# A change to a kernel

A Trainium2 kernel in Tile. Each change is traced through the code before it is run; then its result is given, and at the end why.

## The inputs

From the reference program:

~~~python
kernel_name = 'mk_perceiver_d2_seqx_r4_8e91da'
~~~

The reference program's inputs, by name, type and shape:

~~~text
x: float32 [32, 64, 256]
ctx_1024: float32 [32, 1601, 256]
mask_BxS2_ik0: int32 [32, 1601]
L0_xattn_wq: float32 [256, 256]
L0_xattn_bq: float32 [256]
L0_xattn_wk: float32 [256, 256]
L0_xattn_bk: float32 [256]
L0_xattn_wv: float32 [256, 256]
L0_xattn_bv: float32 [256]
L0_xattn_wo: float32 [256, 256]
L0_xattn_bo: float32 [256]
L0_attn_basis_q: float32 [32, 256]
L0_attn_phase_q: float32 [256, 32]
L0_attn_amp_q: float32 [256, 32]
L0_attn_basis_k: float32 [32, 256]
L0_attn_phase_k: float32 [256, 32]
L0_attn_amp_k: float32 [256, 32]
L0_attn_basis_v: float32 [32, 256]
L0_attn_phase_v: float32 [256, 32]
L0_attn_amp_v: float32 [256, 32]
L0_attn_basis_o: float32 [32, 256]
L0_attn_phase_o: float32 [256, 32]
L0_attn_amp_o: float32 [256, 32]
L0_ffn_Wg: float32 [256, 1]
L0_ffn_Wq: float32 [256, 256]
L0_ffn_Wk: float32 [256, 256]
L0_ffn_Wv: float32 [256, 256]
L0_ffn_Wo: float32 [256, 256]
L1_xattn_q_w: float32 [256, 256]
L1_xattn_q_b: float32 [256]
L1_xattn_k_w: float32 [256, 256]
L1_xattn_k_b: float32 [256]
L1_xattn_v_w: float32 [256, 256]
L1_xattn_v_b: float32 [256]
L1_attn_ln_gamma: float32 [256]
L1_attn_ln_beta: float32 [256]
L1_attn_w_qkv: float32 [256, 3072]
L1_attn_w_out: float32 [1024, 256]
L1_attn_log_temp: float32 [1]
L1_ffn_Wq: float32 [256, 512]
L1_ffn_bq: float32 [512]
L1_ffn_bn_gamma: float32 [64]
L1_ffn_bn_beta: float32 [64]
L1_ffn_sub_key0: float32 [32, 32]
L1_ffn_sub_key1: float32 [32, 32]
L1_ffn_expert_down: float32 [256, 256]
L1_ffn_expert_up: float32 [256, 256]
~~~

## The kernel

This version passes the check below. Parts that the changes do not touch are left out, as marked.

~~~python
import math
from contextlib import ExitStack
import concourse.bass as bass
import concourse.tile as tile
from concourse import bass_isa, mybir
from concourse._compat import with_exitstack
from concourse.masks import make_identity
F32 = mybir.dt.float32
F32R = mybir.dt.float32r
BF16 = mybir.dt.bfloat16
I32 = mybir.dt.int32
AF = mybir.ActivationFunctionType
ALU = mybir.AluOpType
AX = mybir.AxisListType
PSUM = bass.MemoryType.PSUM
DRAM = bass.MemoryType.DRAM
P = 128
NB, NQ, D = 32, 64, 256
NT = NB * NQ // P
NTOK = NB * NQ
NG = NB // 4
NK = 1601
NCH = (NK + P - 1) // P
NKP = NCH * P
NKE = NK + 1
KEYGROUPS = [(0, 3), (3, 3), (6, 3), (9, 2), (11, 2)]
KG = 3 * P
NATGROUPS = [(0, 401), (401, 400), (801, 400), (1201, 400)]
PARTS = (0, 0, 0, 1, 1, 2)
QPARTS = (0, 1, 2, 0, 1, 0)
NH = 32
INNER = 1024
MAGIC = 12582912.0
NEG = -1.0e30
def drain(steps):
    while True:
        try:
            next(steps)
        except StopIteration as end:
            return end.value
class Kernel:
    def __init__(self, ctx, tc, ins, out):
# ... lines 43 to 45 left out
        self.const = ctx.enter_context(tc.tile_pool(name="const", bufs=1))
        self.X = self.const.tile([P, NT, D], F32, tag="X", name="X")
        self.ident = self.const.tile([P, P], F32, tag="ident", name="ident")
        make_identity(nc, self.ident)
        self.identb = self.const.tile([P, P], BF16, tag="identb", name="identb")
        nc.vector.tensor_copy(self.identb, self.ident)
        self.mhalf = self.const.tile([P, 64], F32, tag="mhalf", name="mhalf")
        nc.gpsimd.memset(self.mhalf, -0.5)
        self.sc = ctx.enter_context(tc.tile_pool(name="sa1_sc", bufs=1))
        keep = ctx.enter_context(tc.tile_pool(name="keep", bufs=1, space=DRAM))
        self.hd = keep.tile([P, NT, D], F32, tag="hd", name="hd")
        self.wid = keep.tile([2, P, 3 * INNER], BF16, tag="wid", name="wid")
        self.wod = keep.tile([P, 8, D], BF16, tag="wod", name="wod")
        self.mh = self.const.tile([P, NT], F32, tag="mh", name="mh")
    def evac(self, dst, src):
        self.flip ^= 1
        if self.flip:
            self.nc.scalar.copy(dst, src)
        else:
            self.nc.vector.tensor_copy(dst, src)
    def load_natural(self, dst, src):
        self.nc.sync.dma_start(dst, src.rearrange("(n p) m -> p n m", p=P))
    def load_cols(self, pool, src, n, name):
        t = pool.tile([P, n], F32, tag=name, name=name)
        with self.nc.allow_non_contiguous_dma(reason="a bias, once"):
            self.nc.sync.dma_start(t, src.rearrange("(n p) -> p n", p=P))
        return t
    def load_row(self, pool, src, n, name):
        t = pool.tile([P, n], F32, tag=name, name=name)
        self.nc.sync.dma_start(t, src.unsqueeze(0).to_broadcast([P, n]))
        return t
    def load_weight(self, pool, name):
        w = pool.tile([P, 2, D], F32, tag=name, name=name)
        self.load_natural(w, self.ins[name])
        return w
    def load_weight_T(self, pool, ps, name):
        raw = pool.tile([P, 2, D], F32, tag="wraw", name=f"raw_{name}", bufs=2)
        self.load_natural(raw, self.ins[name])
        w = pool.tile([P, 2, D], F32, tag=name, name=name)
        for ic in range(2):
            tp = ps.tile([P, 512], F32, tag="mm", name=f"tp_{name}_{ic}")
            for oc in range(2):
                self.nc.tensor.transpose(
                    tp[:, oc * P : (oc + 1) * P], raw[:, oc, ic * P : (ic + 1) * P], self.ident
                )
            self.evac(w[:, ic, :], tp[:, :D])
        return w
    def inv_sqrt(self, pool, var, eps, name):
        nc = self.nc
        shape = list(var.shape)
        v = pool.tile(shape, F32, tag="isq_v", name=f"{name}_v")
        y = pool.tile(shape, F32, tag="isq_y", name=f"{name}_y")
        t = pool.tile(shape, F32, tag="isq_t", name=f"{name}_t")
# ... lines 99 to 106 left out
    def norm_stats(self, pool, src, name):
        nc = self.nc
        st = pool.tile([P, NT, 6], F32, tag="ln_st", name=f"{name}_st")
        mv = pool.tile([P, NT, 2], F32, tag="ln_mv", name=f"{name}_mv")
        for t in range(NT):
            nc.vector.bn_stats(st[:, t, :], src[:, t, :])
            nc.vector.bn_aggr(mv[:, t, :], st[:, t, :])
        return mv, self.inv_sqrt(pool, mv[:, :, 1], 1e-5, name)
    def layernorm_T(self, pool, ps, dst, name):
        nc = self.nc
        mv, rstd = self.norm_stats(pool, self.X, name)
        for g in range(4):
            xn = pool.tile([P, 4, D], F32, tag="ln_xn", name=f"{name}_xn{g}", bufs=2)
# ... lines 120 to 125 left out
            for cc in range(2):
                tp = ps.tile([P, 512], F32, tag="mm", name=f"{name}_tp{g}_{cc}")
# ... lines 128 to 132 left out
    def project(self, ps, w, xT, col, n, name):
        t = ps.tile([P, 512], F32, tag="mm", name=name)
        for cc in range(2):
            self.nc.tensor.matmul(
                t[:, :n], w[:, cc, col : col + P], xT[:, cc, :], start=(cc == 0), stop=(cc == 1)
            )
        return t
    def power(self, pool, v, name):
        nc = self.nc
        shape = list(v.shape)
        y = pool.tile(shape, F32, tag="rq_y", name=f"{name}_y")
        t = pool.tile(shape, F32, tag="rq_t", name=f"{name}_t")
        nc.gpsimd.tensor_tensor(y, v, self.mhalf[:, : shape[1]], ALU.pow)
        nc.gpsimd.tensor_tensor(t, y, y, ALU.mult)
        nc.gpsimd.tensor_tensor(t, t, v, ALU.mult)
        nc.gpsimd.tensor_scalar(t, t, -0.5, 1.5, ALU.mult, ALU.add)
        nc.gpsimd.tensor_tensor(y, y, t, ALU.mult)
        return y
    def rsqrt(self, pool, var, eps, name):
        v = pool.tile(list(var.shape), F32, tag="rq_v", name=f"{name}_v")
        self.nc.gpsimd.tensor_scalar(v, var, eps, None, ALU.add)
        return self.power(pool, v, name)
    def split_fp32r(self, pool, src, name, tag):
        nc = self.nc
        hi = pool.tile(list(src.shape), F32R, tag=f"{tag}_hi", name=f"{name}_hi")
        lo = pool.tile(list(src.shape), F32R, tag=f"{tag}_lo", name=f"{name}_lo")
        nc.vector.tensor_copy(hi, src)
        nc.vector.tensor_tensor(lo, src, hi.bitcast(F32), ALU.subtract)
        return hi, lo
    def cosine(self, pool, dst, ph, name, tags):
# ... lines 163 to 167 left out
        n = pool.tile(shape, F32, tag=tags[0], name=f"{name}_n")
        r = pool.tile(shape, F32, tag=tags[1], name=f"{name}_r")
# ... lines 170 to 177 left out
    WNAMES = (
# ... lines 179 to 181 left out
    def load_x(self, t, n):
        xin = self.ins["x"].rearrange("b q d -> (b q) d").rearrange("(t p) d -> p t d", p=P)
        self.nc.sync.dma_start(self.X[:, t : t + n, :], xin[:, t : t + n, :])
    def biases(self, wp, n, which):
        b = self.WNAMES[n][3]
        got = []
        for x in which:
            full = self.ins[b % x if n else b + x]
            if x == "v":
                got.append(self.load_row(wp, full, D, f"b{x}{n}"))
            else:
                got.append(self.load_cols(wp, full, 2, f"b{x}{n}"))
        return got
    def stream_setup(self, wp, bg, bank):
# ... lines 196 to 201 left out
        self.wT = wp.tile([P, D], F32, tag="wT", name="wT")
        self.woT = wp.tile([NH, D], F32, tag="woT", name="woT")
        self.basT = wp.tile([P, 2, P], F32, tag="basT", name="basT")
        ph = bg.tile([P, 2, 4 * NH], F32, tag="kz", name="ph")
        am = bg.tile([P, 2, 4 * NH], F32, tag="pT", name="am")
        bas = bg.tile([P, D], F32, tag="kT", name="bas")
# ... lines 208 to 215 left out
        self.own = wp.tile([P, 8], F32, tag="own", name="own")
# ... lines 217 to 219 left out
        self.blk = wp.tile([P, P], F32, tag="blk", name="blk")
# ... lines 221 to 223 left out
        self.blkb = wp.tile([P, P], BF16, tag="blkb", name="blkb")
        nc.vector.tensor_copy(self.blkb, self.blk)
        yield
        self.eye = wp.tile([P, NQ], F32, tag="eye", name="eye")
        nc.vector.tensor_tensor(self.eye, self.ident[:, :64], self.ident[:, 64:], ALU.add)
        tri = bg.tile([P, P], F32, tag="oT", name="tri")
# ... lines 230 to 234 left out
        self.tri = wp.tile([P, NQ], F32, tag="tri", name="tri64")
# ... lines 236 to 238 left out
        self.v2 = wp.tile([P, 4, 8, 32], F32, tag="v2", name="v2")
        nc.gpsimd.memset(self.v2, 0.0)
        nc.gpsimd.memset(self.v2[:, :, :, 16:17], 1.0)
        w = bg.tile([P, 2, 4 * NH], F32, tag="e", name="w_holo")
# ... lines 243 to 266 left out
        for c0 in (0, half):
            n = min(half, NK - c0)
            mi = bg.tile([NB, half], I32, tag="kz", name=f"mi{c0}")
# ... lines 270 to 272 left out
            mf = bg.tile([NB, half], BF16, tag="pT", name=f"mf{c0}")
# ... lines 274 to 276 left out
    def temperature(self):
        nc, sc = self.nc, self.sc
        lt = sc.tile([P, 1], F32, tag="lt", name="sa1_lt")
# ... lines 280 to 284 left out
        tr = sc.tile([P, 1], F32, tag="tr", name="sa1_tr")
        tg = sc.tile([P, 1], F32, tag="tg", name="sa1_tg")
# ... lines 287 to 295 left out
    def affine_grids(self, bg):
        nc = self.nc
        self.gb = []
        for i, x in enumerate(("gamma", "beta")):
# ... lines 300 to 305 left out
            m = self.sc.tile([P, 1], F32, tag="gb_m", name=f"sa1_{x}_m")
# ... lines 307 to 309 left out
            t = bg.tile([P, D], F32, tag="sp", name=f"sa1_{x}_t")
# ... lines 311 to 315 left out
    def weight_pieces(self, which):
        if which == "L1_attn_w_qkv":
            return [
                (self.ins[which][i * P : (i + 1) * P, c : c + 256], self.wid[i, :, c : c + 256])
                for i in range(2) for c in range(0, 3 * INNER, 256)
            ]
        return [
            (
                self.ins[which][i * P : (i + 1) * P, :], self.wod[:, i, :]
            )
            for i in range(8)
        ]
    def weight_max(self, bg, which, got):
        nc = self.nc
        for i, (src, _) in enumerate(self.weight_pieces(which)):
            shape = [P] + list(src.shape)[1:]
            w = bg.tile(shape, F32, tag="sp", name=f"{which}_a{i}")
# ... lines 333 to 340 left out
    def weight_grid(self, which, got):
        m = self.all_max(self.sc, got, f"{which}_am")
        yield
        yield
        self.wscale[which] = yield from self.grid_steps(self.sc, m, f"{which}_g")
        yield
    def weight_round(self, bg, which):
        nc = self.nc
        for i, (src, dst) in enumerate(self.weight_pieces(which)):
            shape = [P] + list(src.shape)[1:]
            w = bg.tile(shape, F32, tag="sp", name=f"{which}_b{i}")
# ... lines 352 to 354 left out
            r = bg.tile(shape, BF16, tag="spr", name=f"{which}_r{i}")
# ... lines 356 to 361 left out
    def twice_normed(self, small, bg, t):
        nc = self.nc
        h = bg.tile([P, D], F32, tag="sp", name=f"sa1_h{t}")
        for i, src in enumerate((self.X[:, t, :], h)):
            name = f"sa1_n{i}_{t}"
            st = small.tile([P, 2, 6], F32, tag="st", name=f"{name}_st")
            mv = small.tile([P, 2, 2], F32, tag="mv", name=f"{name}_mv")
# ... lines 369 to 383 left out
    def stream(self):
        nc, tc, ins = self.nc, self.tc, self.ins
        with ExitStack() as ctx:
            def pool(tag, bufs=1, **kw):
                return ctx.enter_context(tc.tile_pool(name=f"st_{tag}", bufs=bufs, **kw))
# ... lines 389 to 405 left out
            self.rows = dram.tile([NB, 3, NKP], BF16, tag="rows", name="rows")
            self.wscale = {}
            acc = ps_a.tile([P, 8, NQ], F32, tag="acc", name="acc")
            nc.vector.memset(acc, 0.0)
            def layer(b):
                return b // NB
            def nrows(b):
                return (96, 98) if layer(b) == 0 else (97, 99)
            banks = [0, 0]
            def bank(name):
                banks[0] += 1
                banks[1] ^= 1
                return ps_m.tile([P, 512], F32, tag=f"mm{banks[1]}", name=name)
            def normed(g, name):
                x = self.X[:, 2 * g : 2 * g + 2, :]
                st = small.tile([P, 2, 6], F32, tag="st", name=f"{name}_st{g}")
                mv = small.tile([P, 2, 2], F32, tag="mv", name=f"{name}_mv{g}")
# ... lines 423 to 428 left out
                xn = bg.tile([P, 2, D], F32, tag="xn", name=f"{name}_xn{g}")
# ... lines 430 to 442 left out
                xT = bg.tile([P, 2, 2 * P], F32, tag="xT", name=f"{name}_xT{g}")
# ... lines 444 to 446 left out
            def project(dst, w, xT, name):
                t = bank(name).rearrange("p (c n) -> p c n", c=2)
                for oc in range(2):
                    for cc in range(2):
                        nc.tensor.matmul(
                            t[:, oc, :], w[:, cc, oc * P : (oc + 1) * P], xT[:, cc, :],
                            start=(cc == 0), stop=(cc == 1),
                        )
                return t
            qsts = {}
            def queries(n, g):
# ... lines 458 to 462 left out
                qf = bg.tile([P, 2, 2 * P], F32, tag="qf", name=f"{name}_qf{g}")
# ... lines 464 to 469 left out
                qs = bg.tile([P, 3, 2, 2 * P], BF16, tag="e", name=f"{name}_qs{g}")
# ... lines 471 to 476 left out
                qd = dq.tile([3, D, 2 * P], BF16, tag="qd", name=f"{name}_qd{g}")
# ... lines 478 to 480 left out
                q = kq.tile([P, 16, 2 * P], BF16, tag="qst", name=f"{name}_qst{g}")
# ... lines 482 to 492 left out
            def heads_out(raw, name, f=""):
# ... lines 494 to 499 left out
                rs = small.tile([P, 16], F32, tag="rs", name=f"{name}_rc")
                nc.vector.reciprocal(rs, tp[:, :, 16])
                o = bg.tile([P, 16, 16], F32, tag=f + "o", name=f"{name}_o")
# ... lines 503 to 507 left out
            def flipped(o, name, f=""):
                tp = bank(f"{name}_oT").rearrange("p (c n) -> p c n", n=P)
                for c in range(2):
                    nc.tensor.transpose(tp[:, c, :], o[:, c * P : (c + 1) * P], self.ident)
                oT = bg.tile([P, 2, P], F32, tag=f + "oT", name=f"{name}_oTs")
                nc.scalar.copy(oT, tp[:, :2, :])
                yield
                return oT
            def finish(n, t):
                name = f"xa{n}_{t}"
                raw = bg.tile([P, 8, NQ], F32, tag="fraw", name=f"{name}_raw")
# ... lines 519 to 537 left out
            def attention(g, name, qT, kT, mask, out):
                def own_keys(t, c):
                    kz = bg.tile([P, 2, 8, NQ], F32, tag="kz", name=f"{name}_kz{g}_{t}_{c}")
                    for b in range(2):
                        nc.gpsimd.tensor_tensor(
                            kz[:, b],
                            kT[:, c, (2 * t + b) * NQ : (2 * t + b + 1) * NQ]
                            .unsqueeze(1).to_broadcast([P, 8, NQ]),
                            self.own.unsqueeze(2).to_broadcast([P, 8, NQ]), ALU.mult,
                        )
                        yield
                    return kz
                for t in range(2):
                    e = bg.tile([P, 2, 8, NQ], F32, tag="e", name=f"{name}_e{g}_{t}")
                    kz = yield from own_keys(t, 0)
                    for c in range(2):
                        sp = bank(f"{name}_s{g}_{t}_{c}").rearrange("p (h k) -> p h k", k=NQ)
                        if mask is not None:
                            nc.tensor.matmul(
                                sp, self.blkb,
                                mask[:, t, :].unsqueeze(1).to_broadcast([P, 8, NQ]),
                                start=True, stop=False,
                            )
# ... lines 561 to 567 left out
                        mx = small.tile([P, 8], F32, tag="mx8", name=f"{name}_mx{g}_{t}_{c}")
                        nc.vector.tensor_reduce(mx, sp, AX.X, ALU.max)
                        nc.vector.tensor_tensor(
                            e[:, c], sp, mx.unsqueeze(2).to_broadcast([P, 8, NQ]), ALU.subtract
                        )
                        yield
# ... lines 574 to 577 left out
                    pT = bg.tile([P, 8, P], F32, tag="pT", name=f"{name}_pT{g}_{t}")
# ... lines 579 to 599 left out
                    raw = bg.tile([P, 8, NQ], F32, tag="kz", name=f"{name}_raw{g}_{t}")
# ... lines 601 to 620 left out
            def self0(g):
# ... lines 622 to 628 left out
                rT = bg.tile([3 * NH, 2 * P], F32, tag="oT", name=f"sa0_rT{g}")
# ... lines 630 to 637 left out
                qT = bg.tile([P, 2, 2 * P], F32, tag="qf", name=f"sa0_qT{g}")
# ... lines 639 to 646 left out
                kT = bg.tile([P, 2, 2 * P], F32, tag="kT", name=f"sa0_kT{g}")
# ... lines 648 to 651 left out
                def out(t, oT):
# ... lines 653 to 658 left out
                    ro = bg.tile([NH, P], F32, tag="ro", name=f"sa0_rs{g}_{t}")
# ... lines 660 to 667 left out
            def ffn0(g):
# ... lines 669 to 676 left out
                def two(tag):
                    return small.tile([P, 2], F32, tag=f"ff_{tag}", name=f"ff0_{tag}{g}")
                def wide(tag, dt=F32):
                    return bg.tile([P, 2, NQ], dt, tag=f"ff_{tag}", name=f"ff0_{tag}{g}")
# ... lines 681 to 700 left out
                own, rank = two("own"), two("rank")
                eye2 = self.eye.unsqueeze(1).to_broadcast([P, 2, NQ])
                nc.vector.tensor_tensor(dg, row, eye2, ALU.mult)
                nc.vector.tensor_reduce(own, dg, AX.X, ALU.add)
                yield
                ob = own.unsqueeze(2).to_broadcast([P, 2, NQ])
                nc.vector.tensor_tensor(dg, row, ob, ALU.is_equal)
                nc.vector.tensor_tensor(
                    dg, dg, self.tri.unsqueeze(1).to_broadcast([P, 2, NQ]), ALU.mult
                )
                yield
# ... lines 712 to 726 left out
                qT = bg.tile([P, 2, 2 * P], F32, tag="qf", name=f"ff0_qT{g}")
# ... lines 728 to 730 left out
                kT = bg.tile([P, 2, 2 * P], F32, tag="kT", name=f"ff0_kT{g}")
# ... lines 732 to 736 left out
                def out(t, oT):
                    ao = bank(f"ff0_ao{g}_{t}")
                    for c in range(2):
                        nc.tensor.matmul(
                            ao[:, :D], oT[:, c, :], self.wff[3][:, c, :],
                            start=(c == 0), stop=(c == 1),
                        )
                    x = self.X[:, 2 * g + t, :]
                    nc.vector.scalar_tensor_tensor(
                        x, ao[:, :D], gsel[:, t : t + 1], x, ALU.mult, ALU.add
                    )
                    yield
                yield from attention(g, "ff0", qT, kT, mask, out)
            def load(b, g):
                c0, n = KEYGROUPS[g]
                raw = inp.tile([P, 2, KG], F32, tag="raw", name=f"raw{b}_{g}")
                nc.sync.dma_start(
                    raw[:, :, : n * P],
                    ins["ctx_1024"][b % NB, :, c0 * P : (c0 + n) * P].rearrange(
                        "(c p) n -> p c n", p=P
                    ),
                )
                return raw
            def split(b, g, raw):
                n = KEYGROUPS[g][1] * P
                hi = inp.tile([P, 2, KG], F32R, tag="chi", name=f"chi{b}_{g}")
                lo = inp.tile([P, 2, KG], F32R, tag="clo", name=f"clo{b}_{g}")
                nc.vector.tensor_copy(hi[:, :, :n], raw[:, :, :n])
                nc.gpsimd.tensor_tensor(
                    lo[:, :, :n], raw[:, :, :n], hi[:, :, :n].bitcast(F32), ALU.subtract
                )
                return hi, lo
            kds, vs, ksts = {}, {}, {}
            seq = [(b, g) for b in range(2 * NB) for g in range(len(KEYGROUPS))]
            def weight(n, x):
                raw = inp.tile([P, 2, D], F32, tag="raw", name=f"wraw{n}_{x}")
                self.load_natural(raw, ins[self.WNAMES[n][x]])
                return raw
            def cut(raw, n, x):
                return self.split_fp32r(wp, raw, f"w{n}_{x}", f"w{x}")
            def projections():
# ... lines 778 to 782 left out
                for i, (b, g) in enumerate(seq):
                    c0, n = KEYGROUPS[g]
                    k0 = c0 * P
                    m = min(n * P, NKE - k0)
                    if b % NB == 0 and g == 0:
                        parts[i + 1] = split(*seq[i + 1], raws.pop(i + 1))
                        if b == 0:
# ... lines 790 to 793 left out
                    if g == 0:
                        kds[b] = dkv.tile([3, D, NKP], BF16, tag="kd", name=f"kd{b}")
                        vs[b] = []
                    v = vp_.tile(
# ... lines 798 to 801 left out
                    if i + 2 < len(seq):
                        raws[i + 2] = load(*seq[i + 2])
                    if i + 1 < len(seq) and i + 1 in raws:
                        parts[i + 1] = split(*seq[i + 1], raws.pop(i + 1))
                    hi, lo = parts.pop(i)
                    ks = work.tile([P, 3, 2, KG], BF16, tag="ks", name=f"ks{b}_{g}")
                    r = work.tile([P, 2, KG], F32, tag="kr", name=f"kr{b}_{g}", bufs=1)
# ... lines 809 to 854 left out
            PER_BATCH = sum(
                12 * max(min(n * P, NKE - c0 * P), P) + 6 * D * n for c0, n in KEYGROUPS
            )
            def fetch(u):
                b, q4 = divmod(u, 4)
                first, NA = (1, 98) if layer(b) == 0 else (0, 99)
                k = kp_.tile([P, 4, NKE], BF16, tag="kst", name=f"kst{u}")
# ... lines 862 to 868 left out
                nc.sync.dma_start(
                    k[96:NA, :, :NK],
                    self.rows[b % NB, first:, :NK].unsqueeze(1).to_broadcast([NA - 96, 4, NK]),
                )
                ksts[u] = k
            def tokens(u):
                b, q4 = divmod(u, 4)
                return qsts[b // 4], 4 * q4, slice((b % 4) * NQ, (b % 4 + 1) * NQ)
            def maxima(u):
                q, h0, tok = tokens(u)
                k = ksts[u]
                NR, NA = nrows(u // 4)
                mx = small.tile([P, 2, 4], F32, tag="mx", name=f"mx{u}")
                mm = small.tile([P, 2, 3], BF16, tag="mm", name=f"mm{u}")
                nc.gpsimd.memset(mm[:, :, 0:1], 1.0)
                for p in range(2):
                    for g, (k0, n) in enumerate(NATGROUPS):
                        sp = ps_n.tile([P, 512], F32, tag="sp", name=f"sp{u}_{p}_{g}")
# ... lines 887 to 893 left out
                neg = small.tile([P, 2], F32, tag="neg", name=f"neg{u}")
# ... lines 895 to 898 left out
                rp = ps_t.tile([P, 512], F32, tag="tp", name=f"rp{u}")
# ... lines 900 to 909 left out
            def probabilities(u, i):
                q, h0, tok = tokens(u)
                k = ksts[u]
                NA = nrows(u // 4)[1]
                two = min(2, NCH - 2 * i)
                m = min(P, NK - 2 * i * P)
                sp = ps_t.tile([P, 2, 4, NQ], F32, tag="tp", name=f"tp{u}_{i}")
# ... lines 917 to 923 left out
                e = pt.tile([P, 2, 4, NQ], F32, tag="e", name=f"e{u}_{i}")
                nc.scalar.activation(e[:m, :two], sp[:m, :two], AF.Exp)
                return e
            def weighted(u, i, e):
                b, q4 = divmod(u, 4)
                slot = 2 * q4 + b % 2
                v = vs[b]
                for c in range(2 * i, min(2 * i + 2, NCH)):
                    m = min(P, NK - c * P)
                    for h in range(4):
                        nc.tensor.matmul(
                            acc[32 * h : 32 * h + 17, slot, :], v[c][:m, 4 * q4 + h, :],
                            e[:m, c - 2 * i, h, :], start=(c == 0), stop=(c == NCH - 1),
                        )
            NU = 2 * NB * 4
            proj = projections()
            made = [0]
            def keys_values(target, slack=0.0):
                while made[0] < target * PER_BATCH and (
                    banks[0] < 2 or made[0] < (target - slack) * PER_BATCH
                ):
                    got = next(proj, None)
                    if got is None:
                        return
                    made[0] += got
            ends, spare, groups, current = [], [], [], []
            def prepare():
                yield from self.affine_grids(bg)
                for which, n in (("L1_attn_w_qkv", 24), ("L1_attn_w_out", 8)):
                    got = self.sc.tile([P, n], F32, tag=f"wm{n}", name=f"{which}_m")
                    yield from self.weight_max(bg, which, got)
                    yield from self.weight_grid(which, got)
                    yield from self.weight_round(bg, which)
                yield from self.temperature()
            def end_step():
                for queue in (ends, spare):
                    while queue:
# ... lines 961 to 964 left out
                        if n == 1:
                            spare.append((2, t, self.twice_normed(small, bg, t)))
                        elif n == 0 and t % 2 == 1:
                            g = t // 2
                            groups.append((128 + 16 * g - 2, self0(g)))
                            groups.append((128 + 16 * g - 1, ffn0(g)))
            def group_step():
                while current or groups:
                    if not current:
                        groups.sort(key=lambda x: x[0])
                        current.append(groups.pop(0)[1])
                    if next(current[0], True) is None:
                        return
                    current.pop()
# ... lines 979 to 981 left out
            self.wq = wp.tile([P, 2, D], F32, tag="wq", name="wq")
            self.load_natural(self.wq, ins[self.WNAMES[0][0]])
            self.bq, self.bk, self.bv = self.biases(wp, 0, "q"), self.biases(wp, 0, "k"), []
            ones = bg.tile([NB, NKP], BF16, tag="e", name="ones")
# ... lines 986 to 998 left out
            LEAD = 1.5
# ... lines 1000 to 1005 left out
            for u in range(NU):
                b, q4 = divmod(u, 4)
                if u == 132:
                    spare.append((2, 0, prepare()))
                if u % 16 == 1 and u + 15 < NU:
                    groups.append((u + 15, queries(*divmod((u + 15) // 16, NG))))
                if u + 2 < NU and u + 2 not in ksts:
                    keys_values((u + 2) // 4 + 1)
                    fetch(u + 2)
                nat = maxima(u + 1) if u + 1 < NU else iter(())
                for i in range(4):
# ... lines 1017 to 1021 left out
                    for done in late:
                        weighted(*done)
                        if done[1] == 6 and done[0] % 8 == 7:
                            n, t = divmod(done[0] // 8, NT)
                            ends.append((n, t, finish(n, t)))
# ... lines 1027 to 1038 left out
            while ends or spare:
                end_step()
            assert not groups and not current
    def all_max(self, pool, cols, name):
        nc = self.nc
        part = pool.tile([P, 1], F32, tag="am_part", name=f"{name}_part")
        got = pool.tile([P, 1], F32, tag=name, name=name)
        nc.vector.tensor_reduce(part, cols, AX.X, ALU.max)
        nc.gpsimd.partition_all_reduce(got, part, P, bass_isa.ReduceOp.max)
        return got
    def grid_steps(self, pool, m, name):
        nc = self.nc
        m2 = pool.tile([P, 1], F32, tag="gr_m", name=f"{name}_m")
        f = pool.tile([P, 1], F32, tag="gr_f", name=f"{name}_f")
        c = pool.tile([P, 1], F32, tag="gr_c", name=f"{name}_c")
        s = pool.tile([P, 1], F32, tag=f"{name}_s", name=f"{name}_s")
        inv = pool.tile([P, 1], F32, tag=f"{name}_i", name=f"{name}_i")
# ... lines 1056 to 1066 left out
    def grid(self, pool, m, name):
        return drain(self.grid_steps(pool, m, name))
    def times(self, pool, a, b, name):
        t = pool.tile([P, 1], F32, tag=name, name=name)
        self.nc.vector.tensor_tensor(t, a, b, ALU.mult)
        return t
    def below(self, pool, k, name):
        c = pool.tile([P, 1], F32, tag=name, name=name)
        self.nc.vector.tensor_scalar(c, k, 1.0, 0.5, ALU.min, ALU.mult)
        self.nc.vector.tensor_scalar(c, c, -0.5, None, ALU.add)
        return c
    def exact_exp(self, pool, x, name):
        nc = self.nc
        n = pool.tile([P, 1], F32, tag="ex_n", name=f"{name}_n")
        r = pool.tile([P, 1], F32, tag="ex_r", name=f"{name}_r")
        p = pool.tile([P, 1], F32, tag="ex_p", name=f"{name}_p")
        e = pool.tile([P, 1], I32, tag="ex_e", name=f"{name}_e")
# ... lines 1084 to 1098 left out
    def l1_self(self, one, qk):
        nc, tc, sc = self.nc, self.tc, self.sc
        temp = self.temp
        with ExitStack() as ctx:
            keep = ctx.enter_context(tc.tile_pool(name="sa1_keep", bufs=1))
            small = ctx.enter_context(tc.tile_pool(name="sa1_small", bufs=2))
            psum = ctx.enter_context(tc.tile_pool(name="sa1_ps", bufs=1, space=PSUM))
            wout = keep.tile([P, 8, D], BF16, tag="wout", name="sa1_wout")
            v2 = keep.tile([P, NB, 512], BF16, tag="v2", name="sa1_v2")
            rz = keep.tile([P, NT, 2, 8], F32, tag="rz", name="sa1_rz")
            negb = keep.tile([P, P], BF16, tag="negb", name="sa1_negb")
            hw = ctx.enter_context(ExitStack())
            hwp = hw.enter_context(tc.tile_pool(name="sa1_hw", bufs=1, side="right"))
            hT = hwp.tile([P, 2, NTOK], BF16, tag="hT", name="sa1_hT")
            wi = hwp.tile([P, 2, 3 * INNER], BF16, tag="wi", name="sa1_wi")
            first = hw.enter_context(ExitStack())
            h_pool = first.enter_context(tc.tile_pool(name="sa1_h", bufs=1))
            ctx.enter_context(tc.manual_schedule())
            turns = {}
            def two(name, tags=(0, 1, 2, 3)):
                turns[tags] = turns.get(tags, -1) + 1
                tag = tags[turns[tags] % len(tags)]
                return psum.tile([P, 1024], F32, tag=f"ps{tag}", name=name)
            def whole(name, shape, dt=F32):
                return fl.tile(shape, dt, tag=name.split("@")[0], name=f"sa1_{name}")
            h = h_pool.tile([P, NT, D], F32, tag="h", name="sa1_h")
# ... lines 1125 to 1131 left out
            fl = first.enter_context(tc.tile_pool(name="sa1_hf", bufs=2))
            s_h, i_h = self.grid(sc, self.all_max(sc, self.mh, "sa1_mhm"), "sa1_gh")
            s_w, s_o = self.wscale["L1_attn_w_qkv"][0], self.wscale["L1_attn_w_out"][0]
            for g in range(4):
# ... lines 1136 to 1142 left out
                for cc in range(2):
                    for i in range(4):
# ... lines 1145 to 1150 left out
                        )
                dst = hT[:, :, g * 512 : (g + 1) * 512].rearrange("p c (i n) -> p c i n", n=P)
                nc.scalar.copy(dst[:, 0], tp[:, 0])
                nc.vector.tensor_copy(dst[:, 1], tp[:, 1])
            first.close()
            fl = hw.enter_context(tc.tile_pool(name="sa1_fl", bufs=3, side="right"))
            def qkv(n, name):
                t = two(f"{name}{n}").rearrange("p (i n) -> p i n", i=2)
                if n < 32:
                    oc, g = divmod(n, 2)
                    for cc in range(2):
                        for i in range(2):
                            k = (2 * g + i) * 512
                            nc.tensor.matmul(
                                t[:, i, :], wi[:, cc, oc * P : (oc + 1) * P],
                                hT[:, cc, k : k + 512], start=(cc == 0), stop=(cc == 1),
                            )
                    return (
# ... lines 1169 to 1172 left out
                for i in range(2):
                    k = (2 * b2 + i) * NQ
                    for cc in range(2):
                        for x in range(2):
                            nc.tensor.matmul(
                                t[64 * x : 64 * x + 64, i, :], hT[:, cc, k : k + NQ],
                                wi[:, cc, 2 * INNER :].rearrange(
                                    "p (m x n) -> p m x n", m=4, x=2
# ... lines 1181 to 1184 left out
            mx = sc.tile([P, 48], F32, tag="mxq", name="sa1_mxq")
# ... lines 1186 to 1200 left out
            def scaled(n, x, k, c, share):
                t = whole(f"fi@s{n}", list(x.shape))
                if n % share == share - 1:
                    nc.vector.tensor_scalar(t, x, k, c, ALU.mult, ALU.add)
                else:
                    nc.scalar.activation(t, x, AF.Identity, bias=c, scale=k)
                return t
            def floored(t, dst):
                nc.vector.tensor_scalar(dst, t, MAGIC, MAGIC, ALU.add, ALU.subtract)
# ... lines 1210 to 1218 left out
            fl = ctx.enter_context(tc.tile_pool(name="sa1_fl2", bufs=3))
            def e(t):
                return qk[:, t].rearrange("p s a n -> p (s a n)").bitcast(F32)
            def dots(t, name, tags=(0, 1, 2, 3)):
                d = two(name, tags).rearrange("p (j a k) -> p j a k", j=2, k=NQ)
                for p in range(8):
                    for b2 in range(2):
                        n = slice(b2 * NQ, (b2 + 1) * NQ)
                        for j in range(2):
                            r = slice(64 * j, 64 * j + 64)
                            nc.tensor.matmul(
                                d[n, j, p, :], qk[r, t, 0, p, n], qk[r, t, 1, p, n],
                                start=True, stop=True,
                            )
                return d.rearrange("p j a k -> p (j a) k")
            mx = sc.tile([P, NT], F32, tag="mxd", name="sa1_mxd")
# ... lines 1235 to 1246 left out
            for t in range(NT + 2):
                if t + 1 < NT:
                    held[t + 1] = dots(t + 1, f"sa1_dq{t + 1}", (0, 1))
                if t < NT:
# ... lines 1251 to 1254 left out
                    top = small.tile([P, 16], F32, tag="top", name=f"sa1_top{t}")
                    tr = small.tile([P, 16], F32, tag="tr", name=f"sa1_topr{t}")
                    tb = small.tile([P, 16], F32, tag="tb", name=f"sa1_topb{t}")
                    tn = small.tile([P, 16], BF16, tag="tn", name=f"sa1_topn{t}")
# ... lines 1259 to 1270 left out
                if 1 <= t <= NT:
                    r, b, tn = held[t - 1]
                    u = two(f"sa1_u{t - 1}", (2, 3)).rearrange("p (j a k) -> p j a k", j=2, k=NQ)
                    for j in range(2):
# ... lines 1275 to 1277 left out
                        nc.tensor.matmul(
                            u[:, j], self.identb,
                            tn[:, a].unsqueeze(2).to_broadcast([P, 8, NQ]),
                            start=False, stop=True,
                        )
# ... lines 1283 to 1297 left out
            mx = sc.tile([P, NT], F32, tag="mxo", name="sa1_mxo")
            for t in range(NT + 2):
                if t < NT:
# ... lines 1301 to 1307 left out
                    nc.gpsimd.tensor_tensor(
                        x_, et, rows[:, t].unsqueeze(2).to_broadcast([P, 16, NQ]), ALU.mult
                    )
                    nc.vector.tensor_scalar(rf, xf, MAGIC, MAGIC, ALU.add, ALU.subtract)
# ... lines 1312 to 1357 left out
            mf = sc.tile([P, NT // 4], F32, tag="mxf", name="sa1_mxf")
# ... lines 1359 to 1395 left out
            def add(t, n):
                r = whole(f"r@f{t}", [P, 4, D], BF16)[:, :n, :]
                b = whole(f"b@f{t}", [P, 4, D], BF16)[:, :n, :]
                y = ys[t // 4][:, t % 4 : t % 4 + n, :]
                nc.vector.tensor_scalar(r, y, MAGIC, MAGIC, ALU.add, ALU.subtract)
                nc.vector.tensor_tensor(b, y, r, ALU.is_lt)
                nc.vector.tensor_tensor(r, r, b, ALU.subtract)
                x = self.X[:, t : t + n, :]
                nc.vector.scalar_tensor_tensor(x, r, s_f, x, ALU.mult, ALU.add)
            return self.pk_front(ctx, qk, add, two)
    NE, NKEY, PAD = 256, 32, 36
    SENT, HIT = -1.0e30, 1.0e30
    def pk_setup(self, one, psum):
        nc, ins, NKEY = self.nc, self.ins, self.NKEY
        def tile(name, shape):
            return one.tile(shape, F32, tag=name, name=f"pk_{name}")
# ... lines 1412 to 1426 left out
        for i in range(2):
            h = slice(64 * i, 64 * i + 64)
            nc.sync.dma_start(self.gam[h], ins["L1_ffn_bn_gamma"].unsqueeze(1))
            nc.sync.dma_start(self.bet[h], ins["L1_ffn_bn_beta"].unsqueeze(1))
        self.load_natural(self.up, ins["L1_ffn_expert_up"])
        yield
# ... lines 1433 to 1466 left out
        yield
    def pk_products(self, gp, hT, g, ecs):
        for i, ec in enumerate(ecs):
            for cc in range(2):
                self.nc.tensor.matmul(
                    gp[:, i, :], self.dT[:, cc, ec * P : (ec + 1) * P],
                    hT[:, cc, g * 512 : (g + 1) * 512], start=(cc == 0), stop=(cc == 1),
                )
    def pk_front(self, ctx, qk, add, two):
        nc, tc = self.nc, self.tc
        small = ctx.enter_context(tc.tile_pool(name="pk_fs", bufs=2))
        work = ctx.enter_context(tc.tile_pool(name="pk_fw", bufs=2))
        flat = qk.rearrange("p t s a n -> p (t s a n)").bitcast(F32)
        hT = flat[:, : 2 * NTOK].rearrange("p (c n) -> p c n", c=2)
        qT = flat[:, 2 * NTOK : 6 * NTOK].rearrange("p (c n) -> p c n", c=4)
        G = flat[:, 6 * NTOK :].rearrange("p (c n) -> p c n", c=2)
        st = small.tile([P, 4, 4, 6], F32, tag="st", name="pk_st")
        def banks(name):
            return two(name).rearrange("p (i n) -> p i n", i=2)
        def normed(t, n):
            st = small.tile([P, 4, 6], F32, tag="lst", name=f"pk_lst{t}")
            mv = small.tile([P, 4, 2], F32, tag="lmv", name=f"pk_lmv{t}")
# ... lines 1489 to 1492 left out
            xn = work.tile([P, 4, D], F32, tag="xn", name=f"pk_xn{t}")
# ... lines 1494 to 1500 left out
            off = small.tile([P, 4], F32, tag="off", name=f"pk_off{t}")
# ... lines 1502 to 1509 left out
        def flipped(t, n, xn):
            tp = banks(f"pk_xt{t}")
            for cc in range(2):
                for i in range(n):
                    nc.tensor.transpose(
                        tp[:, cc, i * P : (i + 1) * P], xn[:, i, cc * P : (cc + 1) * P],
                        self.ident,
                    )
            nc.scalar.copy(hT[:, :, t * P : (t + n) * P], tp[:, :, : n * P])
        def queries(t, n, c2):
            sl = slice(t * P, (t + n) * P)
            q = banks(f"pk_q{t}_{c2}")
            for i in range(2):
                c = 2 * c2 + i
                for cc in range(2):
                    nc.tensor.matmul(
                        q[:, i, : n * P], self.wqx[:, cc, c * P : (c + 1) * P], hT[:, cc, sl],
                        start=(cc == 0), stop=(cc == 1),
                    )
# ... lines 1529 to 1533 left out
        def query_stats(g):
            for c in range(4):
                nc.vector.bn_stats(st[:, c, g, :], qT[:, c, g * 512 : (g + 1) * 512])
# ... lines 1537 to 1562 left out
        mv = small.tile([P, 8, 2], F32, tag="mv", name="pk_mv")
        for c in range(4):
            nc.vector.bn_aggr(mv[:, c, :], st[:, c].rearrange("p a b -> p (a b)"))
        def one(name):
            return small.tile([P, 1], F32, tag=name, name=f"pk_{name}")
# ... lines 1568 to 1571 left out
        gp = banks("pk_gp0")
        self.pk_products(gp, hT, 0, (0, 1))
        nc.scalar.activation(G[:, :, :512], gp, AF.Gelu)
        nc.vector.tensor_copy(mv[:, 4:, :].rearrange("p c i -> p (c i)"), mp[:, :8])
        less, var, y, t = one("less"), one("var"), one("bn_y"), one("bn_t")
        dm = small.tile([P, 8], F32, tag="dm", name="pk_dm")
# ... lines 1578 to 1590 left out
        )
        return hT, qT, G
    def l1_ffn(self, hT, qT, G):
        nc, tc = self.nc, self.tc
        NE, NKEY, PAD, SENT, HIT = self.NE, self.NKEY, self.PAD, self.SENT, self.HIT
        with ExitStack() as ctx:
            big = ctx.enter_context(tc.tile_pool(name="pk_big", bufs=1))
            small = ctx.enter_context(tc.tile_pool(name="pk_small", bufs=2))
            work = ctx.enter_context(tc.tile_pool(name="pk_w", bufs=2))
            psum = ctx.enter_context(tc.tile_pool(name="pk_ps", bufs=2, space=PSUM))
            ctx.enter_context(tc.manual_schedule())
            n2 = big.tile([P, NT, 16], F32, tag="n2", name="pk_n2")
            ss = [big.tile([P, 16, PAD], F32, tag=f"s{i}", name=f"pk_s{i}") for i in range(3)]
            for s in ss:
                nc.gpsimd.memset(s[:, :, NKEY:], SENT)
            def bank(name, tag):
                return psum.tile([P, 512], F32, tag=tag, name=name, bufs=1 + (tag in "bce"))
            def squared(g, c):
                q = qT[:, c, g * 512 : (g + 1) * 512]
                q2 = work.tile([P, 512], F32, tag="q2", name=f"pk_q2{g}_{c}", bufs=4)
                nc.scalar.activation(q2, q, AF.Square, bias=self.shift, scale=self.scl)
                if g == 0:
                    nc.vector.tensor_scalar(q, q, self.scl, self.shift, ALU.mult, ALU.add)
                else:
                    nc.scalar.activation(q, q, AF.Identity, bias=self.shift, scale=self.scl)
                return q2
            def length(g, c, i, q2):
                nc.tensor.matmul(
                    nps[g][:, i, c, :], q2[:, i * P : (i + 1) * P], self.grp,
                    start=True, stop=True,
                )
            def lengths(g, c):
                if c == 0:
                    nps[g] = bank(f"pk_np{g}", "a")[:, :64].rearrange(
                        "p (i c g) -> p i c g", i=4, c=4
                    )
                q2 = squared(g, c)
                for i in range(4):
                    length(g, c, i, q2)
            def rooted(g, i, n):
                v = n2[:, 4 * g + i : 4 * g + i + n, :]
                np_ = nps[g][:, i : i + n].rearrange("p i c g -> p i (c g)")
                nc.scalar.activation(v, np_, AF.Sqrt)
            def inverted(g, i, n):
                v = n2[:, 4 * g + i : 4 * g + i + n, :]
                nc.vector.tensor_scalar(v, v, 1e-12, None, ALU.max)
                nc.vector.reciprocal(v, v)
            def scores(t):
                sp = bank(f"pk_sp{t}", "b")
                for c in range(4):
                    nc.tensor.matmul(
                        sp[:, c * P : (c + 1) * P], qT[:, c, t * P : (t + 1) * P], self.kbd,
                        start=True, stop=True,
                    )
                raw = work.tile([P, 16, NKEY], F32, tag="sraw", name=f"pk_sraw{t}")
                nc.scalar.copy(raw.rearrange("p g k -> p (g k)"), sp)
                raws[t] = raw
            def scaled(t):
                nc.gpsimd.tensor_tensor(
                    ss[t % 3][:, :, :NKEY], raws.pop(t),
                    n2[:, t, :].unsqueeze(2).to_broadcast([P, 16, NKEY]), ALU.mult,
                )
            def raised(t):
                w = work.tile([P, 16, NKEY], F32, tag="w", name=f"pk_wt{t}", bufs=3)
                nc.scalar.activation(w, ss[t % 3][:, :, :NKEY], AF.Exp)
                return w
            def chosen(t, w):
                s = ss[t % 3]
                m8 = work.tile([P, 16, 8], F32, tag="m8", name=f"pk_m8{t}")
                for g in range(16):
                    nc.vector.max(m8[:, g, :], s[:, g, :NKEY])
                nc.vector.memset(m8[:, :, 4:], SENT)
                hit = work.tile([P, 16, PAD], F32, tag="hit", name=f"pk_hit{t}")
                for g in range(16):
                    nc.vector.match_replace(hit[:, g, :], m8[:, g, :], s[:, g, :], HIT)
                later(t)
                nc.vector.scalar_tensor_tensor(
                    w, hit[:, :, :NKEY], HIT, w, ALU.is_equal, ALU.mult
                )
                z = work.tile([P, 8, 2], F32, tag="z", name=f"pk_z{t}")
                nc.vector.tensor_reduce(z.rearrange("p h s -> p (h s)"), w, AX.X, ALU.add)
                nc.vector.reciprocal(z, z)
                w4 = w.rearrange("p (h s) k -> p h s k", s=2)
                past = work.tile([P, 8], F32, tag="past", name=f"pk_past{t}")
                nc.vector.tensor_reduce(past, w4[:, :, 0, 8:], AX.X, ALU.add)
                w0 = work.tile([P, 8, 8], F32, tag="w0", name=f"pk_w0{t}")
                zz = work.tile([P, 8], F32, tag="zz", name=f"pk_zz{t}")
                nc.vector.tensor_tensor(zz, z[:, :, 0], z[:, :, 1], ALU.mult)
                nc.vector.tensor_tensor(past, past, z[:, :, 0], ALU.mult)
                nc.vector.tensor_tensor(
                    w0, w4[:, :, 0, :8], zz.unsqueeze(2).to_broadcast([P, 8, 8]), ALU.mult
                )
                rest = work.tile([P, 1], F32, tag="rest", name=f"pk_rest{t}")
                nc.vector.tensor_reduce(rest, past, AX.X, ALU.add)
                pr = work.tile([P, 8, 8, NKEY], F32, tag="pr", name=f"pk_pr{t}")
                for h in range(8):
                    eng = nc.vector if t == NT - 1 and h % 2 else nc.gpsimd
                    eng.tensor_tensor(
                        pr[:, h], w0[:, h, :].unsqueeze(2).to_broadcast([P, 8, NKEY]),
                        w4[:, h, 1, :].unsqueeze(1).to_broadcast([P, 8, NKEY]), ALU.mult,
                    )
                last = pr[:, 0, 7, NKEY - 1 :]
                nc.gpsimd.tensor_tensor(last, last, rest, ALU.add)
                return pr
            outv = self.out.rearrange("b q d -> (b q) d").rearrange("(t p) d -> t p d", p=P)
            def summed(t):
                wps[t] = bank(f"pk_we{t}", "c")
                prf = prs.pop(t).rearrange("p h i k -> p h (i k)")
                for ec in range(2):
                    for h in range(8):
                        nc.tensor.matmul(
                            wps[t][:, ec * P : (ec + 1) * P], prf[:, h, ec * P : (ec + 1) * P],
                            self.ident, start=(h == 0), stop=(h == 7),
                        )
            def weighted(t):
                aT = work.tile([P, 2, P], F32, tag="aT", name=f"pk_aT{t}")
                nc.vector.tensor_tensor(
                    aT, wps.pop(t)[:, :D].rearrange("p (c n) -> p c n", c=2),
                    G[:, :, t * P : (t + 1) * P], ALU.mult,
                )
                aTs[t] = aT
            def applied(t):
                aT = aTs.pop(t)
                ops[t] = bank(f"pk_op{t}", "d")
                for ec in range(2):
                    nc.tensor.matmul(
                        ops[t][:, :D], aT[:, ec, :], self.up[:, ec, :],
                        start=(ec == 0), stop=(ec == 1),
                    )
            def finished(t):
                y = work.tile([P, D], F32, tag="y", name=f"pk_y{t}")
                nc.vector.tensor_tensor(y, ops.pop(t)[:, :D], self.X[:, t, :], ALU.add)
                nc.sync.dma_start(outv[t], y)
            def later(t):
                if t == 0:
                    inverted(0, 1, 1)
                    scaled(1)
                    raise_(1)
                if t == 1:
                    inverted(0, 2, 2)
                    scaled(2)
                    raise_(2)
                if t % 4 == 2 and t < NT - 2:
                    inverted(t // 4 + 1, 0, 4)
                if 0 < t < NT - 2:
                    scaled(t + 2)
                if 0 <= t - 3:
                    finished(t - 3)
                if 0 <= t - 2 < NT:
                    weighted(t - 2)
            raws, nps, ws, prs, wps, aTs, ops = {}, {}, {}, {}, {}, {}, {}
            def raise_(t):
                ws[t] = raised(t)
            nps[0] = bank("pk_np0", "a")[:, :64].rearrange("p (i c g) -> p i c g", i=4, c=4)
            q2s = [squared(0, c) for c in range(4)]
            for c in range(4):
                length(0, c, 0, q2s[c])
            rooted(0, 0, 1)
            inverted(0, 0, 1)
            scores(0)
# ... lines 1751 to 1753 left out
            for i in range(1, 4):
                for c in range(4):
                    length(0, c, i, q2s[c])
                if i == 1:
                    rooted(0, 1, 1)
            rooted(0, 2, 2)
            for c in range(3):
                lengths(1, c)
            gps = {}
            for t in range(-1, NT + 3):
                if 2 < t + 1 < NT:
                    raise_(t + 1)
                g, c = divmod(t + 6, 4)
                if 0 <= g < 4 and t > 0:
                    lengths(g, c)
                if 0 < t < NT - 2:
                    scores(t + 2)
                for i in {-1: (2,), 0: (3,), 3: (4,), 4: (5,), 6: (6,), 7: (7,)}.get(t, ()):
                    gps[i] = bank(f"pk_gp{i}", "e")
                    self.pk_products(gps[i].unsqueeze(1), hT, i // 2, (i % 2,))
                if t in (2, 4, 8):
                    for i in sorted(gps):
                        sl = slice(i // 2 * 512, i // 2 * 512 + 512)
                        nc.scalar.activation(G[:, i % 2, sl], gps.pop(i), AF.Gelu)
                if g < 4 and c == 3:
                    rooted(g, 0, 4)
                if 0 <= t < NT:
                    prs[t] = chosen(t, ws.pop(t))
# ... lines 1782 to 1785 left out
                if 1 <= t <= NT:
# ... lines 1787 to 1789 left out
    def run(self):
        self.stream()
        with self.tc.tile_pool(name="pk_one", bufs=1) as one, self.tc.manual_schedule():
            held = one.tile([P, NT, 2, 8, P], BF16, tag="qk", name="sa1_qk")
            self.l1_ffn(*self.l1_self(one, held))
@with_exitstack
def kernel_body(ctx: ExitStack, tc: tile.TileContext, ins: dict, out: bass.AP):
    Kernel(ctx, tc, ins, out).run()
def kernel(**inputs):
# ... lines 1799 to 1803 left out
    for name, value in inputs.items():
# ... lines 1805 to 1811 left out
        ins[name] = nc.dram_tensor(
            f"in_{name}_dram", a.shape, mybir.dt.from_np(a.dtype), kind="ExternalInput"
        ).ap()
    out = nc.dram_tensor("out_0_dram", (NB, NQ, D), F32, kind="ExternalOutput").ap()
# ... lines 1816 to 1820 left out
~~~

## The check

Each version is built for the chip and then run in the instruction-level simulator with its race detector on. The run must end, and the outputs must be finite and agree with the reference within bounds. A version can fail by a data race, a semaphore race, a deadlock, NaN or inf, wrong values, a read of memory that it has not written, or a refusal by the build. The simulator fills memory that was never written with NaN and refuses most reads of bytes that still belong to an earlier tile. Tile gives a tile its slot at its first write; tiles of one tag take their slots in the order in which the code first writes them, while other ready work may be reordered; a deadlock over slots is found when the kernel is built.

## Change 1, to the kernel above

~~~diff
--- before.py
+++ after.py
@@ -1757,10 +1757,8 @@
                 if i == 1:
                     rooted(0, 1, 1)
             rooted(0, 2, 2)
-            for c in range(3):
-                lengths(1, c)
             gps = {}
-            for t in range(-1, NT + 3):
+            for t in range(NT + 3):
                 if 2 < t + 1 < NT:
                     raise_(t + 1)
                 g, c = divmod(t + 6, 4)
@@ -1768,14 +1766,11 @@
                     lengths(g, c)
                 if 0 < t < NT - 2:
                     scores(t + 2)
-                for i in {-1: (2,), 0: (3,), 3: (4,), 4: (5,), 6: (6,), 7: (7,)}.get(t, ()):
-                    gps[i] = bank(f"pk_gp{i}", "e")
-                    self.pk_products(gps[i].unsqueeze(1), hT, i // 2, (i % 2,))
                 if t in (2, 4, 8):
                     for i in sorted(gps):
                         sl = slice(i // 2 * 512, i // 2 * 512 + 512)
                         nc.scalar.activation(G[:, i % 2, sl], gps.pop(i), AF.Gelu)
-                if g < 4 and c == 3:
+                if g < 4 and c == 3 and t > 1:
                     rooted(g, 0, 4)
                 if 0 <= t < NT:
                     prs[t] = chosen(t, ws.pop(t))
@@ -1783,6 +1778,13 @@
                     later(t)
                 if t == 0:
                     scores(2)
+                    for c in range(3):
+                        lengths(1, c)
+                if t == 1:
+                    rooted(1, 0, 4)
+                for i in {0: (2,), 1: (3,), 3: (4,), 4: (5,), 6: (6,), 7: (7,)}.get(t, ()):
+                    gps[i] = bank(f"pk_gp{i}", "e")
+                    self.pk_products(gps[i].unsqueeze(1), hT, i // 2, (i % 2,))
                 if 1 <= t <= NT:
                     summed(t - 1)
                 if 2 <= t <= NT + 1:
~~~

### Trace

1. The hunks, in order.
 - Hunk 1a removes the early `lengths(1, c)` for c = 0..2, which use PSUM tag "a", SBUF tag "q2" and qT.
 - Hunk 1b starts the loop at t = 0 instead of -1.
 - Hunk 2a removes the product block (PSUM tag "e", dict `gps`) from before the Gelu block.
 - Hunk 2b adds `t > 1` to the `rooted(g, 0, 4)` condition.
 - Hunk 3 runs `lengths(1, 0..2)` after `scores(2)` at t = 0, adds `rooted(1, 0, 4)` late at t = 1, and puts the product block there with dict {0:2, 1:3, 3:4, 4:5, 6:6, 7:7}.

2. Hunk 1a: does tag "a" still turn over correctly? `bufs=1 + (tag in "bce")` gives "a" one bank. nps[0] is last read by `rooted(0, 2, 2)`, before the loop. nps[1] is first written at t = 0, after that read. `lengths(1, 3)` runs at t = 1, since divmod(7, 4) = (1, 3) and t > 0. All four c values are therefore written before the late `rooted(1, 0, 4)`. nps[2] starts at t = 2 with divmod(8, 4) = (2, 0), after that root. This closes.

3. Is qT group 1 normalised before its scores? `squared` rewrites qT in place for columns 512..1023, which are tokens t = 4..7. `scores(4)` comes at t = 2, after c = 3 at t = 1. `scores(2)` and `scores(3)` read group 0 only. q2 has bufs=4. The group 0 tiles are read by `length(0, c, i, ...)` before the loop, so their slots free up. This closes.

4. Is n2[4..7] rooted before it is inverted? `later(2)` runs `inverted(1, 0, 4)` at t = 2 (2 % 4 == 2). `rooted(1, 0, 4)` is issued at t = 1, after `chosen(1)`. `later(1)` uses only n2[2..3], through `inverted(0, 2, 2)`, `scaled(2)` and `scaled(3)`. For g = 2, c = 3 falls at t = 5, and for g = 3 at t = 9. Both exceed 1, so the old line still fires once each. This closes.

5. Hunk 1b: what else did t = -1 do? `raise_` needs 2 < t+1, `lengths` needs t > 0, `scores` needs t > 0, and divmod(5, 4) = (1, 1) gives no root. Only product 2 ran, and it now runs at t = 0. One line before `later(t)` is left out, so its condition is unseen.

6. Tag "e" has 2 slots. The Gelu block `if t in (2, 4, 8)` now precedes the product block within a trip.
 - t = 0: product 2 is written, gps {2}.
 - t = 1: product 3 is written, gps {2, 3}. Two slots are in use.
 - t = 2: Gelu pops 2 and 3, gps {}.
 - t = 3: product 4 is written, gps {4}.
 - t = 4: Gelu pops 4 alone, then product 5 is written, gps {5}.
 - t = 6: product 6 is written, gps {5, 6}. Both slots are held.
 - t = 7: `bank("pk_gp7", "e")` is a third live tile.
 - t = 8: Gelu would pop 5, 6 and 7.
 In the old order product 5 came before the t = 4 Gelu, so only 6 and 7 were held at t = 8.

7. Can product 7 get a slot? It needs tile 5 released, and the only reader of tile 5 is `nc.scalar.activation(G[:, i % 2, sl], gps.pop(i), AF.Gelu)` at t = 8. Could ScalarE reach that Gelu first? The pool is under `tc.manual_schedule()`, so each queue keeps the written order. At t = 8, `scores(10)` precedes the Gelu (0 < 8 < 14). Its `nc.scalar.copy(raw..., sp)` waits for TensorE matmuls that sit behind product 7. The Trainium skill's TensorE page says matmuls start and complete in program order, and its PSUM page calls the ScalarE queue strict FIFO. The cycle is: product 7 waits for Gelu 5, Gelu 5 is behind the copy of sp10, that copy waits for scores(10), and scores(10) is behind product 7.

8. Is there a spare bank? The tags are a 1, b 2, c 2, d 1 and e 2, which totals 8 banks, all of PSUM. The slot count for "e" is fixed at 2 in any case. No other statement touches tile 5, so nothing releases it earlier.

9. Would the G data be right apart from that? Gelu 5 at t = 8 fills group 2, which is first read by `weighted(8)` in `later(10)`. Group 1 is filled at t = 2 and first read by `weighted(4)` in `later(6)`. Group 3 is filled at t = 8, before `later(14)`. No stale read arises. Operands and shapes are unchanged.

10. The moved lengths, roots and early products all close. The late product block pushes product 5 past the t = 4 Gelu, so three tiles of a two-slot tag are live at t = 7, and the release stands behind work that needs the third. This holds on every schedule and is met at build time as a slot deadlock. The forecast is a deadlock.

Verdict before the run: it deadlocks (chance of passing: 3 in 100).

### Result

The version deadlocked.

~~~text
DeadlockException: Deadlock detected!
Tile pk_gp7_72662 (needed by I-72663, InstMatmult from kernel.py::1471) is waiting for a slot of tag 'e' of pool 'pk_ps' (bufs=2); all of that tag's slots are held by pk_gp5_72352, pk_gp6_72559.
If the tiles on a line above must be live at the same time, raise bufs= for their tag or give some of them another tag.
  line 1818, in kernel: with tile.TileContext(nc) as tc:
~~~

## Trying a fix

Steps 6 and 7 found this fault. Tile pk_gp7 lacks a slot of tag 'e' (bufs=2) because pk_gp5 and pk_gp6 hold both until the Gelu at t = 8. Product 5 must again precede the Gelu at t = 4, so it joins product 4 at t = 3.

~~~diff
--- before.py
+++ after.py
@@ -1783,5 +1783,5 @@
                 if t == 1:
                     rooted(1, 0, 4)
-                for i in {0: (2,), 1: (3,), 3: (4,), 4: (5,), 6: (6,), 7: (7,)}.get(t, ()):
+                for i in {0: (2,), 1: (3,), 3: (4, 5), 6: (6,), 7: (7,)}.get(t, ()):
                     gps[i] = bank(f"pk_gp{i}", "e")
                     self.pk_products(gps[i].unsqueeze(1), hT, i // 2, (i % 2,))
~~~

The pairs 2 and 3, 4 and 5, 6 and 7 are now released by the Gelus at t = 2, 4 and 8, so tag 'e' never holds more than two tiles and PSUM stays at eight banks. Product 5 reads only `hT` and `self.dT`, both ready, and stays in the late block. The remaining risk is a second fault hidden by the deadlock, in the moved lengths or near the left-out condition before `later(t)`; both look sound. Chance of passing: 93 in 100.

The patched version passed the check.

The run confirms that the slot deadlock is gone; the patched version was not run on a chip, and no run tested the moved lengths or roots alone. The patch cures the fault. It gives up only product 5's later place, at t = 4. The "must again precede" holds only while the Gelus and product 7 keep their trips: a Gelu moved from t = 4 to t = 5 would also stand after product 5 at t = 4 and before product 7.

## Why change 1 failed

The deciding rule comes from the slot count and the written order: a tile cannot be replaced when its last reader can run only after the write that needs its slot. TensorE also runs matmuls in order (Trainium skill, TensorE page). Before the change, the product block stood ahead of the Gelu block in each trip, so products 4 and 5 left together.

On a chip. The build stops while the instructions are being ordered, so no program exists and nothing reaches a chip.

The trace in hindsight. The forecast was right. Steps 6 and 7 decided it and hold: the first lists `gps` trip by trip, the second follows the wait. Step 7's "each queue keeps the written order" under `tc.manual_schedule()`, and with it step 10's "on every schedule", rests on builder behaviour that is not printed. Step 5 left the unseen condition around `later(t)` open. The patched version changes only the trip of product 5 and passes with the moved `lengths`, roots and other products in place; that fits steps 2 to 5, though no run tested those moves alone.

To carry over. When a producer block is moved past its consumer within a loop trip, list the live tiles of its tag for every trip against `bufs`, and check that each consumer trip still comes before the write that needs the slot.
